# A change to a kernel

A Trainium2 kernel in raw Bass. Each change is traced through the code before it is run; then its result is given, and at the end why.

## The inputs

From the reference program:

~~~python
kernel_name = 'mk_recurrent_d2_jaxref_r8_ce2b8d'
~~~

The reference program's inputs, by name, type and shape:

~~~text
L0_attn_x: float32 [4, 1024, 256]
L0_attn_Wq: float32 [256, 256]
L0_attn_bq: float32 [256]
L0_attn_Bq: float32 [16, 256]
L0_attn_Aq: float32 [256, 16]
L0_attn_Wk: float32 [256, 256]
L0_attn_bk: float32 [256]
L0_attn_Bk: float32 [16, 256]
L0_attn_Ak: float32 [256, 16]
L0_attn_Wv: float32 [256, 256]
L0_attn_bv: float32 [256]
L0_attn_Bv: float32 [16, 256]
L0_attn_Av: float32 [256, 16]
L0_attn_Wo: float32 [256, 256]
L0_attn_bo: float32 [256]
L0_attn_Bo: float32 [16, 256]
L0_attn_Ao: float32 [256, 16]
L0_ffn_gate_w: float32 [32, 256]
L0_ffn_gate_bias: float32 [32]
L0_ffn_fc1_w: float32 [128, 256]
L0_ffn_fc2_w: float32 [256, 128]
L0_ffn_w1: float32 [32, 128, 128]
L0_ffn_w2: float32 [32, 128, 128]
L0_ffn_shared_up_w: float32 [512, 256]
L0_ffn_shared_down_w: float32 [256, 512]
L1_attn_Wq: float32 [2048, 256]
L1_attn_Wk: float32 [2048, 256]
L1_attn_Wv: float32 [2048, 256]
L1_attn_Wo: float32 [256, 2048]
L1_attn_bo: float32 [256]
L1_ffn_w1: float32 [704, 256]
L1_ffn_w2: float32 [704, 256]
L1_ffn_w3: float32 [256, 704]
~~~

## The kernel

This version passes the check below. Parts that the changes do not touch are left out, as marked.

~~~python
from contextlib import ExitStack
import numpy as np
import concourse.bass as bass
from concourse import mybir
F32 = mybir.dt.float32
FR = mybir.dt.float32r
BF16 = mybir.dt.bfloat16
ALU = mybir.AluOpType
ACT = mybir.ActivationFunctionType
AX = mybir.AxisListType
B, L, D = 4, 1024, 256
NTOK = B * L
CH = 512
NCH = NTOK // CH
E = 32
H0, D0 = 16, 16
# ... lines 17 to 19 left out
NP, NQ = 16, 8
# ... lines 21 to 24 left out
        self.e, self.met = e, {}
    def wait_ge(self, sem, value):
        if value > self.met.get(id(sem), 0):
            self.e.wait_ge(sem, value)
            self.met[id(sem)] = value
class Psum:
    def __init__(self, nc, ctx):
        self.ps = ctx.enter_context(nc.psum_tensor("ps", [128, 8, 512], F32))
        self.full = [ctx.enter_context(nc.semaphore(f"bank{i}_full")) for i in range(8)]
        self.free = [ctx.enter_context(nc.semaphore(f"bank{i}_free")) for i in range(8)]
        self.fills, self.frees, self.at, self.need = [0] * 8, [0] * 8, {}, {}
        self.owner = [[(f, 0)] for f in self.free]
    def stage(self):
        self.at, self.need = {}, {}
        return self
    def take(self, step, *banks, fills=True, also=(), by=None):
        i = banks[0]
        self.fills[i] += fills
        self.frees[i] += by is None
        self.at[step] = (i, self.fills[i], self.frees[i])
        self.need[step] = list(dict.fromkeys(f for j in banks for f in self.owner[j]))
        for j in banks:
            self.owner[j] = [by or (self.free[i], self.frees[i]), *also]
    def ap(self, step):
        return self.ps[:, self.at[step][0], :]
    def pair(self, step):
        i = self.at[step][0]
        return self.ps[:, i:i + 2, :]
    def full_sem(self, step):
        return self.full[self.at[step][0]]
    def free_sem(self, step):
        return self.free[self.at[step][0]]
    def filled(self, step):
        i, n, _ = self.at[step]
        return self.full[i], n
    def emptied(self, step):
        i, _, n = self.at[step]
        return self.free[i], n
    def before(self, step):
        return self.need[step][0]
    def all_before(self, step):
        return self.need[step]
def spread(ap, axis, n):
    x = ap.unsqueeze(axis)
    shape = list(x.shape)
    shape[axis] = n
    return x.broadcast_to(shape)
def mm3(e, out, lh, ll, rh, rl, first, last):
    e.matmul(out, lh, rh, start=first, stop=False)
    e.matmul(out, lh, rl, start=False, stop=False)
    return e.matmul(out, ll, rh, start=False, stop=last)
def scope(nc, ctx, tag):
    def sem(name):
        return ctx.enter_context(nc.semaphore(f"{tag}_{name}"))
# ... lines 79 to 84 stand in the diff
    p += [("turn", 0, 0), ("turn", 0, 1), ("gate", 0), ("latent", 0), ("gate_turn", 0), ("groups", 0),
          ("w_shared",), ("w_experts", 0), ("shared", 0, 0), ("chosen", 0), ("shared", 0, 1), ("eight", 0),
          ("shared", 0, 2), ("weigh", 0), ("shared", 0, 3), ("qk", 0, 0), ("qk", 0, 1), ("qk_rest", 0, 0)]
    begun = {0: [("values", 0, 0)], 1: [("qk_rest", 0, 1), ("qk", 0, 2)], 2: [("values", 0, 1), ("w_experts", 1)],
             3: [("qk_rest", 0, 2), ("qk", 0, 3)], 5: [("qk_rest", 0, 3)], 10: [("w_experts", 2)],
             18: [("w_experts", 3)]}
    plan = {0: [("sums",)], 2: [("begin",)], 4: [("turn", 0)], 5: [("turn", 1)], 6: [("gate",)], 7: [("latent",)],
            8: [("gate_turn",)], 9: [("groups",)], 10: [("qk", 0)], 12: [("qk_rest", 0), ("chosen",)],
# ... lines 93 to 98 stand in the diff
            p.append(("load", c + 2))
        p += [("up", c, 0), ("up", c, 1)]
# ... lines 101 to 121 stand in the diff
        rstd = [sb(f"rs{i}", [128, 4]) for i in range(2)]
        xh = [M["xh"][:, :, i * CH:(i + 1) * CH] for i in range(2)]
        xl = [M["xl"][:, :, i * CH:(i + 1) * CH] for i in range(2)]
        aa = [sb(f"aa{i}", [128, 2, CH], FR) for i in range(2)]
        va = sb("va_", [128, 2, H0, 32])
# ... lines 127 to 137 left out
        hs = [sb(f"hs{i}", [128, 4, CH]) for i in range(2)]
        y = [sb(f"yac{i}", [128, 4, 128]) for i in range(2)]
        yT = sb("yT", [128, CH])
# ... lines 141 to 146 left out
        r_f = yT[:, 0:320].rearrange("p (c o) -> p c o", c=2)
        r_s = hs[0][:, 0:2, :]
        r_1 = [hs[i][:, j:j + 2, :].rearrange("p a b -> p (a b)").rearrange("p (e o) -> p e o", e=8)
               for i, j in ((0, 2), (1, 0), (1, 2), (1, 0))]
# ... lines 151 to 159 stand in the diff
                P.take(s, 3 + (s[1] * E + s[2]) % 3)
            elif s[0] == "down":
                P.take(s, 6 + s[2] % 2)
        x_in = [sem(f"x_in{i}") for i in range(2)]
        w_in, b_in, s_in, e_in = sem("w_in"), sem("b_in"), sem("s_in"), sem("e_in")
# ... lines 165 to 171 stand in the diff
        relu_done, sq_ready, hs_ready, sg_ready = sem("relu"), sem("sq"), sem("hs"), sem("sg")
        y_done, dve_done = sem("y"), sem("dve")
        LOW = {"gate": 1, "latent": 2, "bias": 3, "q": 5, "k": 7, "v": 9, "shared": 10, "experts": 11}
        def x_is_used(c):
            return P.filled(("shared", c, 3) if c else ("qk", 0, 3))
        def sync(e):
            w = Waits(e)
            for s in plan:
                k, c = s[0], s[1] if len(s) > 1 else 0
                if k == "load":
                    if c >= 2:
                        w.wait_ge(*P.emptied(("turn", c - 2, 1)))
                    e.dma_start(xt[c % 2][:, :, :], x_t[c]).then_inc(x_in[c % 2], 16)
                elif k == "weights":
                    e.dma_start(M["ident"][:, :], A["ident"]).then_inc(w_in, 16)
# ... lines 187 to 200 left out
                    e.dma_start(M["sdn"][:, :, :], A["sdnT"].rearrange("(c p) o -> p c o", p=128)).then_inc(e_in, 16)
                    e.dma_start(M["fc2"][:, :], A["fc2T"]).then_inc(e_in, 16)
# ... lines 203 to 210 left out
                elif k == "qk_rest":
                    n, h, m = s[2] // 2, s[2] % 2, 4 * c + s[2]
                    w.wait_ge(*P.emptied(("qk", c, s[2])))
                    dst = X["qk"][n, :, h * 128:(h + 1) * 128, c * CH:(c + 1) * CH].rearrange("s p t -> p s t")
                    e.dma_start(dst, aa[m % 2][:, :, :].bitcast(F32)).then_inc(aa_out[m % 2], 16)
                elif k == "values":
                    w.wait_ge(*P.emptied(s))
# ... lines 218 to 233 stand in the diff
                    w.wait_ge(half_set, 1)
                    w.wait_ge(var_ready, c + 1)
                    e.tensor_tensor(rstd[c % 2][:, :], var[c % 2][:, :], M["half"][:, 0:4],
                                    ALU.pow).then_inc(rstd_ready, 1)
        def scalar(e):
            w = Waits(e)
            def high(n, dst, src):
                e.activation(dst, src, ACT.Copy).then_inc(w_high, 1)
            for s in plan:
# ... lines 243 to 307 left out
                elif k == "mix":
                    w.wait_ge(*P.filled(s))
                    if c or s[2]:
                        w.wait_ge(*P.emptied(("mix", c, 0) if s[2] else ("mix", c - 1, 1)))
# ... lines 312 to 323 left out
        def tensor(e):
            w = Waits(e)
            def three(s, n, lo, hi, o, c):
                for k in range(2):
# ... lines 328 to 337 stand in the diff
                             start=True, stop=True).then_inc(P.full_sem(s), 1)
                elif k == "turn":
                    w.wait_ge(w_in, 16 * 13)
# ... lines 341 to 344 left out
                    m.then_inc(P.full_sem(s), 1)
                elif k == "gate":
                    w.wait_ge(*P.emptied(("turn", c, 0)))
                    w.wait_ge(*P.emptied(("turn", c, 1)))
                    w.wait_ge(w_low, LOW["gate"])
                    three(s, "wg", 0, 0, slice(0, 128), c)
                elif k == "gate_turn":
                    w.wait_ge(*P.emptied(("gate", c)))
# ... lines 353 to 373 left out
                elif k == "up":
                    w.wait_ge(*P.emptied(("latent", c)))
                    w.wait_ge(w_low, LOW["experts"] + s[2] // 8)
                    i, j = s[2] // 16, s[2] % 16
                    mm3(e, P.ap(s), M["w1_h"][i][:, j, :], M["w1_l"][i][:, j, :], lh[c % 2][:, :], ll[c % 2][:, :],
                        True, True).then_inc(P.full_sem(s), 1)
                elif k == "down":
# ... lines 381 to 383 left out
                    for i in range(4):
                        m = e.matmul(P.ap(s)[:, i * 128:(i + 1) * 128], sq[d % 4][:, i * 128:(i + 1) * 128],
                                     M["w2"][:, s[2], :], start=True, stop=True)
                    m.then_inc(P.full_sem(s), 1)
                elif k == "tail_turn":
                    w.wait_ge(*P.emptied(("down", c, E - 1)))
# ... lines 390 to 405 stand in the diff
            def mine(ins):
                nonlocal own
                own += 1
                ins.then_inc(dve_done, 1)
                return own
            def low(dst, src, high, n):
                w.wait_ge(w_high, n)
                e.tensor_tensor(dst, src, high.bitcast(F32), ALU.subtract).then_inc(w_low, 1)
            e.memset(M["half"][:, :], -0.5).then_inc(half_set, 1)
            for s in plan:
# ... lines 416 to 440 left out
                    e.tensor_scalar(M["bqk"][:, 0, :], bk[:, 0, :], 0.25, None, ALU.mult)
                    e.tensor_copy(M["bqk"][:, 1, :], bk[:, 1, :]).then_inc(w_low, 1)
                elif k == "w_lora":
                    n, h = c, s[2]
                    dst = folded[n][:, h, :]
# ... lines 446 to 476 left out
                    e.scalar_tensor_tensor(out=aa[m % 2][:, 1, :], in0=P.ap(s), scalar=M["bqk"][:, n, h:h + 1],
                                           in1=aa[m % 2][:, 0, :].bitcast(F32), op0=ALU.add,
                                           op1=ALU.subtract).then_inc(P.free_sem(s), 1)
# ... lines 480 to 554 left out
                elif k == "down":
# ... lines 556 to 558 left out
                    if s[2] == 0 and c >= 2:
                        w.wait_ge(*P.filled(("tail_turn", c - 2)))
                    for i in range(4):
                        o, src = y[c % 2][:, i, :], P.ap(s)[:, i * 128:(i + 1) * 128]
                        by = cw[c % 2][:, i, s[2]:s[2] + 1]
                        if s[2] == 0:
                            m = e.tensor_scalar(o, src, by, None, ALU.mult)
                        else:
# ... lines 567 to 572 stand in the diff
                                    P.ap(s).rearrange("p (i d) -> p i d", d=256), sg[:, :, :],
                                    ALU.mult).then_inc(P.free_sem(s), 1)
        split = {}
# ... lines 576 to 579 left out
        with nc.Block() as block:
            block.sync(sync)
            block.gpsimd(pool)
            block.scalar(scalar)
            block.tensor(tensor)
# ... lines 585 to 608 stand in the diff
        u, h, c = i // 16, i // 8 % 2, i % 8
        if (h, c) == (0, 1) and u + 2 < units:
            p.append(("load", u + 2))
# ... lines 612 to 624 left out
        if c == 7:
            p += [("pv", i, 1), ("evac", i // 8)]
            if u % 4 == 3:
                if i + 1 == 16 * units:
                    p += side
                    side = [("last",)]
                f0 = 8 * (u // 4) + 4 * h
# ... lines 632 to 652 stand in the diff
        plan = first_attention_plan()
        P = M["banks"].stage()
        n_max = n_score = 0
        last = None
        for s in plan:
# ... lines 658 to 666 left out
            elif s[0] == "last":
                last = 0
            elif s[0] in ("rows", "one", "two", "three"):
                if last is None:
                    P.take(s, 2 * (n_max % 2), 2 * (n_max % 2) + 1)
                    n_max += 1
                else:
# ... lines 674 to 687 stand in the diff
        aT = [sb(f"aT{i}", [128, 2, 128]) for i in range(2)]
# ... lines 689 to 735 stand in the diff
                    gx = M["g"][:, n, :]
                    w.wait_ge(*P.emptied(s))
                    e.tensor_tensor(s2[n % 2][:, :], s1[n % 2][:, :], gx, ALU.mult).then_inc(s2_ready, 1)
# ... lines 739 to 741 left out
        def scalar(e):
            w = Waits(e)
            for s in plan:
                k, n = s[0], s[-1]
                if k == "score":
# ... lines 747 to 749 left out
                    for a in range(2):
                        w.wait_ge(*P.filled((*s, a)))
                        e.activation(pt[(4 * i + 2 * j + a) % 12][:, :], P.ap((*s, a)),
                                     ACT.Exp).then_inc(P.free_sem((*s, a)), 1)
                elif k == "evac":
# ... lines 755 to 757 left out
                    if b >= 2:
                        w.wait_ge(*P.filled(("one", 8 * (b - 2) + 7)))
                    e.activation(oT[b % 2][:, g, h * CH:(h + 1) * CH], P.ap(("group", n)),
                                 ACT.Copy).then_inc(P.free_sem(("group", n)), 1)
        def tensor(e):
            w = Waits(e)
            for s in plan:
                k, n = s[0], s[-1]
                if s in P.at:
# ... lines 767 to 787 stand in the diff
                        w.wait_ge(*P.before((*s, a)))
                    for a in range(2):
                        r = slice(64 * a, 64 * a + KX)
                        e.matmul(P.ap((*s, a)), ks[u % 3][r, j, c * 128:(c + 1) * 128], qs[u % 3][r, h, j, :],
                                 start=True, stop=True).then_inc(P.full_sem((*s, a)), 1)
                elif k == "pv":
                    i, half = s[1], s[2]
# ... lines 795 to 806 stand in the diff
                    b, t = n // 8, n % 8
                    w.wait_ge(*P.emptied(("group", 2 * (4 * b + 3) + t // 4)))
                    for g in range(4):
                        m = e.transpose(P.ap(s)[:, g * 128:(g + 1) * 128], oT[b % 2][:, g, t * 128:(t + 1) * 128],
                                        ident[:, :])
                    m.then_inc(P.full_sem(s), 1)
                elif k == "two":
                    w.wait_ge(*P.emptied(("one", n)))
# ... lines 815 to 817 left out
                    m.then_inc(P.full_sem(s), 1)
                elif k == "three":
                    w.wait_ge(*P.emptied(("two", n)))
# ... lines 821 to 823 left out
                    m.then_inc(P.full_sem(s), 1)
        def vector(e):
            w = Waits(e)
# ... lines 827 to 855 stand in the diff
                    if n >= 2:
                        w.wait_ge(*P.filled(("two", n - 2)))
                    e.reciprocal(rc[n % 2][:, :], p[:, :, 16]).then_inc(rc_ready, 1)
                    w.wait_ge(rc_ready, n + 1)
                    e.tensor_tensor(av[n % 2][:, :].rearrange("p (h d) -> p h d", d=16), p[:, :, 0:16],
                                    spread(rc[n % 2][:, :], 2, 16), ALU.mult).then_inc(P.free_sem(s), 1)
                elif k == "two":
# ... lines 863 to 865 left out
                    e.tensor_copy(aT[n % 2][:, :, :],
                                  P.ap(s)[:, 0:256].rearrange("p (k t) -> p k t", k=2)).then_inc(P.free_sem(s), 1)
# ... lines 868 to 892 left out
def gate_network(nc, A, M, X):
    with ExitStack() as ctx:
        sem, sb = scope(nc, ctx, "n")
        ident = M["ident"]
        plan = gate_network_plan()
        order = list(range(2, NCH)) + [0, 1]
        place = {c: i for i, c in enumerate(order)}
        P = M["banks"].stage()
# ... lines 901 to 918 left out
        one = sb("one", [128, 128])
# ... lines 920 to 931 left out
        hl = [sb(f"hdl{i}", [128, 6, CH], FR) for i in range(2)]
# ... lines 933 to 982 left out
                    e.tensor_tensor(rstd[i % 2][:, :], var[i % 2][:, :], M["half"][:, 0:4],
                                    ALU.pow).then_inc(rstd_ready, 1)
# ... lines 985 to 1063 left out
        def vector(e):
# ... lines 1065 to 1076 left out
            for s in plan:
# ... lines 1078 to 1101 left out
                elif k == "quantize":
# ... lines 1103 to 1113 left out
                    for i in range(3):
                        src = raw[i][:, :, :].rearrange("p a b -> p (a b)")
# ... lines 1116 to 1151 left out
def second_attention_plan():
    p, strides = [], []
    late = []
    def work(n):
# ... lines 1156 to 1159 left out
        if n + 1 < NTURN:
            parts = [("q", 0), ("k", 0), ("q", 1), ("k", 1)]
# ... lines 1162 to 1170 left out
        if 2 * m < NTURN:
            for i in range(4):
                slot = 2 * i + 1 if n % NP or n == 0 else 4 + i
# ... lines 1174 to 1230 left out
    for n in range(NTURN):
        b, at = n // NP, n % NP
        last = at == NP - 1
# ... lines 1234 to 1259 left out
    for at in (s - 2, s - 1, s):
# ... lines 1261 to 1267 left out
def second_attention(nc, A, M, X, out):
    with ExitStack() as ctx:
        sem, sb = scope(nc, ctx, "b")
        ps, ident = M["banks"].ps, M["ident"]
        plan, strides = second_attention_plan()
        P = M["banks"].stage()
# ... lines 1274 to 1278 left out
        parts = [0]
        for n, _ in strides:
            parts.append(parts[-1] + (2 if whole(n) else 4))
        sums = [0]
        for n, _ in strides:
            sums.append(sums[-1] + (2 if whole(n) else 8))
        nm_ready = sem("nm")
# ... lines 1286 to 1341 left out
        qk = [qp, [x[:, 64:64 + L] for x in kp]]
        vv = [sb(f"vv{i}", [128, NQ, 256]) for i in range(2)]
        vb = [sb(f"vb{i}", [128, NQ, 128]) for i in range(2)]
        vs = [sb(f"vs{i}", [128, NQ, 64]) for i in range(2)]
# ... lines 1346 to 1350 left out
        nm = [sb(f"nm{i}", [128, 8]) for i in range(4)]
# ... lines 1352 to 1354 left out
        c_in, v_in = sem("c_in"), sem("v_in")
# ... lines 1356 to 1376 left out
        def added_of(s):
            n, x, half = s
# ... lines 1379 to 1389 left out
        def sync(e):
# ... lines 1391 to 1400 left out
            for s in plan:
# ... lines 1402 to 1418 left out
                elif k == "earlier":
# ... lines 1420 to 1424 left out
                    x, at = vb_of(n) % 2, n % 2 * 128
# ... lines 1426 to 1504 left out
        def scalar(e):
            w = Waits(e)
            for s in plan:
# ... lines 1508 to 1540 left out
                elif k == "evac":
                    t, i = strides[n]
                    if not whole(t) or i % 4 == 3:
                        o, half = ("o", t, i // 4), i // 4
# ... lines 1545 to 1551 left out
        def tensor(e):
            w = Waits(e)
            for s in plan:
# ... lines 1555 to 1558 left out
                if k == "proj":
                    x, half, b = s[2], s[3], n // NP
# ... lines 1561 to 1576 left out
                elif k == "first":
                    t, i = strides[n]
                    q, kk = qp[t % 2], kp[t % 2]
                    half, at = i // 4, P.at[s][0]
# ... lines 1581 to 1598 left out
                elif k == "third":
# ... lines 1600 to 1611 left out
                    else:
# ... lines 1613 to 1615 left out
                        for c in range(3):
                            at = 384 * s[2] + 128 * c
                            m = e.transpose(P.ap(f)[:, c * 128:(c + 1) * 128], pp[n % 3][:, at:at + 128], ident[:, :])
                        m.then_inc(P.full_sem(f), 1)
                elif k == "fourth":
# ... lines 1621 to 1626 left out
                    if whole(t):
                        at = slice(i % 4 * 128, (i % 4 + 1) * 128)
# ... lines 1629 to 1653 left out
        def vector(e):
# ... lines 1655 to 1662 left out
            for s in plan:
# ... lines 1664 to 1673 left out
                elif k == "first":
                    t, i = strides[n]
                    at = P.at[s][0]
# ... lines 1677 to 1734 left out
def build(nc, A, out):
    X = {
        "qk": nc.dram_tensor("qk_parts", [2, 2, 256, NTOK], F32).ap(),
        "v": nc.dram_tensor("v_rows", [NTOK, H0 * 32], F32).ap(),
        "xT": nc.dram_tensor("xT_parts", [2, 2, 128, NTOK], F32).ap(),
        "x1": nc.dram_tensor("x1_rows", [NTOK, D], F32).ap(),
        "g2": nc.dram_tensor("g2_rows", [NTOK, D], F32).ap(),
    }
    with ExitStack() as ctx:
        def sb(name, shape, dt=F32):
            return ctx.enter_context(nc.sbuf_tensor(name, shape, dt))
        M = {
            "banks": Psum(nc, ctx),
            "ident": sb("ident", [128, 128]),
# ... lines 1749 to 1783 stand in the diff
    def t(a):
        return np.ascontiguousarray(np.asarray(a).T)
    f = {k: np.asarray(v) for k, v in inputs.items()}
# ... lines 1787 to 1821 left out
    arrays, A = {}, {}
    for name, a in layout(inputs).items():
        arrays[f"in_{name}"] = a
        A[name] = nc.dram_tensor(f"in_{name}", a.shape, mybir.dt.from_np(a.dtype), kind="ExternalInput").ap()
# ... lines 1826 to 1829 left out
~~~

## The check

Each version is built for the chip and then run in the instruction-level simulator with its race detector on. The run must end, and the outputs must be finite and agree with the reference within bounds. A version can fail by a data race, a semaphore race, a deadlock, NaN or inf, wrong values, a read of memory that it has not written, or a refusal by the build. The simulator fills memory that was never written with NaN and refuses most reads of bytes that still belong to an earlier tile. The race detector takes semaphore waits and drains, with what follows from them, as order. Queue order serves between TensorE's matmuls and transposes, except in the row-tile case below; on another engine it does not order a compute instruction's write after an earlier compute instruction's read, whatever the distance. It also counts as data races, when nothing orders them, two engines on one PSUM bank and 32-partition quadrant, reads included; two matmuls from different row tiles of one tiling mode into one bank and quadrant; and two Pool instructions in which different Q7 cores both read or both write the same 16 partitions, the cores being counted from each operand's start partition. A wait on an engine's compute instruction covers its earlier compute instructions. Most reads of SBUF or PSUM bytes last written under another tensor's name are refused, padding included.

## Change 1, to the kernel above

~~~diff
--- before.py
+++ after.py
@@ -79,6 +79,74 @@
     def sb(name, shape, dt=F32):
         return ctx.enter_context(nc.sbuf_tensor(f"{tag}_{name}", shape, dt))
     return sem, sb
+KS, KX = 48, 50
+BEGUN = 20
+def load_unit(e, X, n, q, k, q_in, k_in):
+    b, g = n // 4, n % 4
+    for m, parts in ((1, (0, 0, 1)), (0, (0, 1, 0))):
+        for h in range(2 if m == 0 else 1):
+            for a in range(2):
+                for r in range(3):
+                    rows = slice(64 * a + 16 * r, 64 * a + 16 * r + 16)
+                    src = X["qk"][m, parts[r], g * 64:(g + 1) * 64, b * L:(b + 1) * L].rearrange(
+                        "(p a d) t -> a d p t", p=2, a=2)[a]
+                    if m:
+                        e.dma_start(k[rows, :, :].bitcast(F32), src).then_inc(k_in, 16)
+                    else:
+                        e.dma_start(q[rows, h, :, :].bitcast(F32), src[:, :, h * CH:(h + 1) * CH]).then_inc(q_in[h], 16)
+def load_values(e, X, b, c, v, v_in):
+    r = b * L + c * 128
+    e.dma_start(v.rearrange("p h d -> p (h d)"), X["v"][r:r + 128, :]).then_inc(v_in, 16)
+def load_ones(e, one, k, ones_in):
+    for a in range(2):
+        dst = k[64 * a + KS:64 * a + KX, :, :].rearrange("r j (n t) -> r (j n) t", t=128)
+        e.dma_start(dst.bitcast(F32), spread(one[:, :], 1, 16).bitcast(F32)).then_inc(ones_in, 16)
+def max_matmuls(e, w, P, s, M, qs, ks):
+    n = s[1]
+    u, half, j, t, h = n // 32, n // 16 % 2, n // 8 % 2, n // 2 % 4, n % 2
+    w.wait_ge(M["q_in"][u % 3][half], 96 * (u // 3 + 1))
+    w.wait_ge(M["k_in"][u % 3], 96 * (u // 3 + 1))
+    for a in range(2):
+        r = slice(64 * a, 64 * a + KS)
+        m = e.matmul(P.pair(s)[:, a, :], qs[u % 3][r, half, j, t * 128:(t + 1) * 128],
+                     ks[u % 3][r, j, h * CH:(h + 1) * CH], start=True, stop=True)
+    m.then_inc(P.full_sem(s), 1)
+def take_max(e, w, P, s, M):
+    kh, jt, h = s[1] // 16, s[1] // 2 % 8, s[1] % 2
+    w.wait_ge(*P.filled(s))
+    w.wait_ge(M["nm_ready"], kh - 2)
+    e.tensor_reduce(M["mx"][kh % 3][:, :, jt, h], P.pair(s), AX.X, ALU.max, negate=True).then_inc(P.free_sem(s), 1)
+def join_max(e, w, P, s, M):
+    n = s[1]
+    w.wait_ge(*P.emptied(("max", 16 * n + 15)))
+    if n >= 4:
+        w.wait_ge(*P.filled(("rows", n - 3)))
+    m = M["mx"][n % 3]
+    e.tensor_tensor(M["nm"][n % 3][:, :].rearrange("p (a j) -> p a j", a=2), m[:, :, :, 0], m[:, :, :, 1],
+                    ALU.min).then_inc(M["nm_ready"], 1)
+def turn_rows(e, w, P, s, M):
+    n = s[1]
+    w.wait_ge(M["nm_ready"], n + 1)
+    e.transpose(P.ap(s)[0:16, 0:128], M["nm"][n % 3][:, :], M["ident"][:, :]).then_inc(P.full_sem(s), 1)
+def split_rows(e, w, P, s, M):
+    n = s[1]
+    p, rows = P.ap(s)[0:16, 0:128], M["n2"][n % 2]
+    w.wait_ge(*P.filled(s))
+    if n >= 2:
+        u = (n - 2) // 2
+        w.wait_ge(M["rows_in"][u % 3][n % 2], 64 * (u // 3 + 1))
+    e.tensor_copy(rows[:, 0, :], p).then_inc(M["n2_high"], 1)
+    w.wait_ge(M["n2_high"], n + 1)
+    e.tensor_tensor(rows[:, 1, :], p, rows[:, 0, :].bitcast(F32), ALU.subtract).then_inc(P.free_sem(s), 1)
+def store_rows(e, w, P, s, M, qs):
+    n = s[1]
+    i, h = n // 2 % 3, n % 2
+    w.wait_ge(*P.emptied(s))
+    for a in range(2):
+        for r in range(2):
+            dst = qs[i][64 * a + KS + r:64 * a + KS + r + 1, h, :, :]
+            e.dma_start(dst.rearrange("a p (t q) -> a (p t) q", q=128).bitcast(F32),
+                        M["n2"][n % 2][8 * a:8 * a + 8, r, :].bitcast(F32)).then_inc(M["rows_in"][i][h], 16)
 def first_half_plan():
     p = [("load", 0), ("weights",), ("load", 1), ("sums", 0), ("begin", 0), ("w_first",)]
     p += [("w_lora", n, k) for n in range(4) for k in range(2)]
@@ -93,6 +161,7 @@
             13: [("qk", 1)], 15: [("qk_rest", 1), ("eight",)], 16: [("qk", 2)], 18: [("qk_rest", 2), ("weigh",)],
             19: [("qk", 3)], 20: [("values", 0)], 21: [("qk_rest", 3)], 22: [("shared", 0)], 24: [("shared", 1)],
             26: [("shared", 2)], 28: [("values", 1)], 30: [("shared", 3)]}
+    begin = (19, 21, 23, 25, 27, 29, 30, 31)
     tail = {1: [("tail_turn",)], 3: [("mix", 0)], 5: [("mix", 1)]}
     for c in range(NCH):
         if c + 2 < NCH:
@@ -101,21 +170,42 @@
         for e in range(E):
             if c:
                 p += [(s[0], c - 1, *s[1:]) for s in tail.get(e, [])]
-                if (c, e) == (NCH - 1, 14):
-                    p.append(("ahead",))
+                if c == NCH - 1 and e in (14, 16):
+                    p.append(("ahead", e // 2 - 7))
             else:
                 p += begun.get(e, [])
             if c + 1 < NCH:
                 p += [(s[0], c + 1, *s[1:]) for s in plan.get(e, [])]
             if e + 2 < E:
                 p.append(("up", c, e + 2))
+            if c == NCH - 1 and e in begin:
+                p.append(("max", begin.index(e)))
             p.append(("down", c, e))
-    return p + [("tail_turn", NCH - 1), ("mix", NCH - 1, 0), ("mix", NCH - 1, 1)]
+    last = NCH - 1
+    more = iter(range(len(begin), BEGUN))
+    def maxima(n):
+        for _ in range(n):
+            x = next(more)
+            p.append(("max", x))
+            if x == 15:
+                p.append(("both", 0))
+    maxima(2)
+    p.append(("tail_turn", last))
+    maxima(1)
+    p.append(("mix_part", last, 0, 0))
+    maxima(2)
+    p += [("mix_part", last, 0, 1), ("mix", last, 0)]
+    maxima(2)
+    p.append(("mix_part", last, 1, 0))
+    maxima(2)
+    p += [("mix_part", last, 1, 1), ("rows", 0), ("mix", last, 1)]
+    maxima(3)
+    return p
 def first_half(nc, A, M, X):
     with ExitStack() as ctx:
         sem, sb = scope(nc, ctx, "f")
         ident = M["ident"]
-        xt = [sb(f"xt{i}", [128, 4, 256]) for i in range(2)]
+        xt = [M["xt"][:, i, :, :] for i in range(2)]
         stats = [sb(f"st{i}", [128, 4, 6]) for i in range(2)]
         mv = [sb(f"mv{i}", [128, 4, 2]) for i in range(2)]
         var = [sb(f"va{i}", [128, 4]) for i in range(2)]
@@ -151,9 +241,22 @@
         folded = r_qkv + [M["wo"]]
         plan = first_half_plan()
         P = M["banks"].stage()
-        small = 0
+        small = n_max = 0
+        in_chunk = sum(s[0] == "max" for s in plan[:plan.index(("down", NCH - 1, E - 1))])
         for s in plan:
-            if s[0] in ("w_lora", "turn", "gate", "gate_turn", "latent", "qk", "values", "shared", "tail_turn", "mix"):
+            if s[0] == "max":
+                x = 3 * (n_max % 2) if s[1] >= in_chunk else 0
+                P.take(s, x, x + 1)
+                n_max += 1
+            elif s[0] == "rows":
+                P.take(s, 6)
+            elif s[0] == "mix_part":
+                if s[3] == 0:
+                    P.take(("mix", *s[1:3]), 5 if s[2] == 0 else 2)
+            elif s[0] in ("tail_turn", "mix") and s[1] == NCH - 1:
+                if s[0] == "tail_turn":
+                    P.take(s, 2)
+            elif s[0] in ("w_lora", "turn", "gate", "gate_turn", "latent", "qk", "values", "shared", "tail_turn", "mix"):
                 P.take(s, small % 3)
                 small += 1
             elif s[0] == "up":
@@ -165,7 +268,7 @@
         w1_in = [sem(f"w1_in{i}") for i in range(4)]
         aa_out = [sem(f"aa_out{i}") for i in range(2)]
         va_out = sem("va_out")
-        half_set, ones_set = sem("half_set"), sem("ones_set")
+        half_set, ones_set, one_set = sem("half_set"), sem("ones_set"), sem("one_set")
         var_ready, rstd_ready, xn_ready, xh_ready = sem("var"), sem("rstd"), sem("xn"), sem("xh")
         w_high, w_low, w_scaled = sem("w_high"), sem("w_low"), sem("w_scaled")
         aa_high = sem("aa_high")
@@ -218,16 +321,30 @@
                     dst = X["v"][c * CH + s[2] * 256:c * CH + (s[2] + 1) * 256, :].rearrange("(i p) f -> p i f", p=128)
                     e.dma_start(dst, va[:, :, :, :].rearrange("p i h d -> p i (h d)")).then_inc(va_out, 16)
                 elif k == "ahead":
-                    w.wait_ge(*P.filled(("up", NCH - 1, 15)))
+                    if c == 0:
+                        w.wait_ge(*P.filled(("up", NCH - 1, 15)))
+                    else:
+                        w.wait_ge(*P.filled(("values", NCH - 1, 1)))
+                        w.wait_ge(*P.filled(("shared", NCH - 1, 3)))
                     for i in range(2):
                         w.wait_ge(aa_out[i], 16 * 2 * 2)
-                    load_unit(e, X, 0, M["q0"], M["k0"], M["q0_in"], M["k0_in"])
+                    w.wait_ge(one_set, 1)
+                    load_unit(e, X, c, M["qs"][c], M["ks"][c], M["q_in"][c], M["k_in"][c])
+                    load_ones(e, M["one"], M["ks"][c], M["ones_in"])
+                    if c == 1:
+                        w.wait_ge(*P.filled(("turn", NCH - 1, 1)))
+                        w.wait_ge(va_out, 16 * 2 * 2)
+                        for i in range(4):
+                            load_values(e, X, 0, i, M["v0"][i], M["v0_in"])
+                elif k == "rows":
+                    store_rows(e, w, P, s, M, M["qs"])
             for i in range(2):
                 w.wait_ge(aa_out[i], 16 * 2 * NCH)
             w.wait_ge(va_out, 16 * 2 * NCH)
         def pool(e):
             w = Waits(e)
             e.memset(va[:, :, :, 16:32], 1.0).then_inc(ones_set, 1)
+            e.memset(M["one"][:, :].bitcast(F32), 1.0).then_inc(one_set, 1)
             for s in plan:
                 k, c = s[0], s[1] if len(s) > 1 else 0
                 if k == "sums":
@@ -328,10 +445,17 @@
                     m = mm3(e, P.ap(s), M[f"{n}_h"][:, k, o], M[f"{n}_l"][:, k, o], xh[c % 2][:, k, :],
                             xl[c % 2][:, k, :], k == 0, k == 1)
                 m.then_inc(P.full_sem(s), 1)
+            def mixed(s, i):
+                c, t = s[1], slice((2 * s[2] + i) * 128, (2 * s[2] + i + 1) * 128)
+                o = P.ap(s)[:, i * 256:(i + 1) * 256]
+                for n in range(4):
+                    e.matmul(o, hs[c % 2][:, n, t], M["sdn"][:, n, :], start=n == 0, stop=False)
+                return e.matmul(o, yT[:, t], M["fc2"][:, :], start=False, stop=True)
             for s in plan:
                 k, c = s[0], s[1] if len(s) > 1 else 0
-                if s in P.at:
-                    w.wait_ge(*P.before(s))
+                if s in P.at and not (k == "mix" and c == NCH - 1):
+                    for ready in P.all_before(s):
+                        w.wait_ge(*ready)
                 if k == "w_lora":
                     w.wait_ge(w_in, 16 * 13)
                     e.matmul(P.ap(s)[:, 0:256], lora[0:16, c, s[2] * 128:(s[2] + 1) * 128], lora[0:16, c, 256:512],
@@ -390,16 +514,24 @@
                     for i in range(4):
                         m = e.transpose(P.ap(s)[:, i * 128:(i + 1) * 128], y[c % 2][:, i, :], ident[:, :])
                     m.then_inc(P.full_sem(s), 1)
-                elif k == "mix":
+                elif k == "mix" and c < NCH - 1:
                     w.wait_ge(hs_ready, 4 * (c + 1))
                     w.wait_ge(*P.emptied(("tail_turn", c)))
                     for i in range(2):
-                        t = slice((2 * s[2] + i) * 128, (2 * s[2] + i + 1) * 128)
-                        o = P.ap(s)[:, i * 256:(i + 1) * 256]
-                        for n in range(4):
-                            e.matmul(o, hs[c % 2][:, n, t], M["sdn"][:, n, :], start=n == 0, stop=False)
-                        m = e.matmul(o, yT[:, t], M["fc2"][:, :], start=False, stop=True)
+                        m = mixed(s, i)
                     m.then_inc(P.full_sem(s), 1)
+                elif k == "mix_part":
+                    mix, i = ("mix", c, s[2]), s[3]
+                    w.wait_ge(*P.before(mix))
+                    w.wait_ge(hs_ready, 4 * (c + 1))
+                    w.wait_ge(*P.emptied(("tail_turn", c)))
+                    m = mixed(mix, i)
+                    if i == 1:
+                        m.then_inc(P.full_sem(mix), 1)
+                elif k == "max":
+                    max_matmuls(e, w, P, s, M, M["qs"], M["ks"])
+                elif k == "rows":
+                    turn_rows(e, w, P, s, M)
         def vector(e):
             w = Waits(e)
             own = 0
@@ -567,6 +699,12 @@
                             w.wait_ge(*(P.emptied(("down", c, s[2] - 1)) if i == 3 else (y_done, 3 * (d - 1) + i + 1)))
                             m = e.scalar_tensor_tensor(out=o, in0=src, scalar=by, in1=o, op0=ALU.mult, op1=ALU.add)
                         m.then_inc(P.free_sem(s) if i == 3 else y_done, 1)
+                elif k == "max":
+                    take_max(e, w, P, s, M)
+                elif k == "both":
+                    join_max(e, w, P, s, M)
+                elif k == "rows":
+                    split_rows(e, w, P, s, M)
                 elif k == "mix":
                     w.wait_ge(sg_ready, 2 * c + s[2] + 1)
                     e.tensor_tensor(M["g"][:, 4 * c + 2 * s[2]:4 * c + 2 * s[2] + 2, :],
@@ -585,24 +723,21 @@
             block.vector(vector)
 def first_attention_plan():
     units = 4 * B
-    p = [("load", 0), ("load_v", 0), ("load", 1)]
-    late, emitted = [], 0
+    p = [("load_v", 0)]
+    late, emitted = [], BEGUN
     def ahead(slot):
         nonlocal emitted
         out = []
         while late and late[0][0] <= slot:
             out.append(late.pop(0)[1])
-        n = min(slot + 24, 18 + slot * 10 // 8, 32 * units)
+        n = min(slot + 24, BEGUN + slot * 10 // 8, 32 * units)
         while emitted < n:
             out.append(("max", emitted))
             emitted += 1
             if emitted % 16 == 0:
                 out.append(("both", emitted // 16 - 1))
-                late.append((slot + (1 if slot else 0), ("rows", emitted // 16 - 1)))
+                late.append((slot + (2 if slot < 16 else 3), ("rows", emitted // 16 - 1)))
         return out
-    p += ahead(0)
-    while late:
-        p.append(late.pop(0)[1])
     p += [("score", 0, j) for j in range(2)]
     side = []
     for i in range(16 * units):
@@ -632,21 +767,7 @@
                 for n in range(6):
                     side += [(s, f0 + n - lag) for lag, s in ((2, "three"), (1, "two"), (0, "one")) if 0 <= n - lag < 4]
     return p + side
-def load_unit(e, X, n, q, k, q_in, k_in):
-    b, g = n // 4, n % 4
-    for m, parts in ((1, (0, 0, 1)), (0, (0, 1, 0))):
-        for h in range(2 if m == 0 else 1):
-            for a in range(2):
-                for r in range(3):
-                    rows = slice(64 * a + 16 * r, 64 * a + 16 * r + 16)
-                    src = X["qk"][m, parts[r], g * 64:(g + 1) * 64, b * L:(b + 1) * L].rearrange(
-                        "(p a d) t -> a d p t", p=2, a=2)[a]
-                    if m:
-                        e.dma_start(k[rows, :, :].bitcast(F32), src).then_inc(k_in, 16)
-                    else:
-                        e.dma_start(q[rows, h, :, :].bitcast(F32), src[:, :, h * CH:(h + 1) * CH]).then_inc(q_in[h], 16)
 def first_attention(nc, A, M, X):
-    KS, KX = 48, 50
     with ExitStack() as ctx:
         sem, sb = scope(nc, ctx, "a")
         ident = M["ident"]
@@ -674,14 +795,11 @@
                     P.take(s, last % 8)
                     last += 1
         pv_at = {s[1:]: i + 1 for i, s in enumerate(s for s in plan if s[0] == "pv")}
-        qs = [M["q0"]] + [sb(f"q{i}", [128, 2, 2, CH], FR) for i in range(1, 3)]
-        ks = [M["k0"]] + [sb(f"k{i}", [128, 2, L], FR) for i in range(1, 3)]
-        vs = [sb(f"v{i}", [128, 8, H0, 32]) for i in range(2)]
+        qs = M["qs"] + [sb("q2", [128, 2, 2, CH], FR)]
+        ks = M["ks"] + [sb("k2", [128, 2, L], FR)]
+        va, vb = sb("v0", [128, 4, H0, 32]), sb("v1", [128, 8, H0, 32])
+        vs = [M["v0"] + [va[:, c, :, :] for c in range(4)], [vb[:, c, :, :] for c in range(8)]]
         pt = [sb(f"pt{i}", [128, CH]) for i in range(12)]
-        one = sb("one", [2, 128], FR)
-        mx = [sb(f"mx{i}", [128, 2, 8, 2]) for i in range(3)]
-        nm = [sb(f"nm{i}", [128, 16]) for i in range(3)]
-        n2 = [sb(f"n2{i}", [16, 2, 128], FR) for i in range(2)]
         oT = [sb(f"oT{i}", [128, 4, L]) for i in range(2)]
         rc = [sb(f"rc{i}", [128, 16]) for i in range(2)]
         av = [sb(f"av{i}", [128, 256]) for i in range(2)]
@@ -689,47 +807,33 @@
         s1 = [sb(f"s1{i}", [128, 256]) for i in range(2)]
         s2 = [sb(f"s2{i}", [128, 256]) for i in range(2)]
         xb = [sb(f"xb{i}", [128, 256]) for i in range(3)]
-        q_in = [M["q0_in"]] + [[sem(f"q_in{i}{h}") for h in range(2)] for i in range(1, 3)]
-        k_in = [M["k0_in"]] + [sem(f"k_in{i}") for i in range(1, 3)]
-        rows_in = [[sem(f"rows_in{i}{h}") for h in range(2)] for i in range(3)]
-        v_in = [sem(f"v_in{i}") for i in range(2)]
+        q_in, k_in, rows_in, nm_ready = M["q_in"], M["k_in"], M["rows_in"], M["nm_ready"]
+        v_in = [M["v0_in"], sem("v1_in")]
         xb_in = [sem(f"xb_in{i}") for i in range(3)]
-        one_set, ones_in, nm_ready, n2_high = sem("one_set"), sem("ones_in"), sem("nm"), sem("n2_high")
+        ones_in = [M["ones_in"], M["ones_in"], sem("ones_in2")]
         pv_done, rc_ready, s2_ready, x1_ready = sem("pv"), sem("rc"), sem("s2"), sem("x1")
         def sync(e):
             w = Waits(e)
-            w.wait_ge(one_set, 1)
-            for x in ks:
-                for a in range(2):
-                    dst = x[64 * a + KS:64 * a + KX, :, :].rearrange("r j (n t) -> r (j n) t", t=128)
-                    e.dma_start(dst.bitcast(F32), spread(one[:, :], 1, 16).bitcast(F32)).then_inc(ones_in, 16)
+            load_ones(e, M["one"], ks[2], ones_in[2])
             for s in plan:
                 k, n = s[0], s[-1]
                 if k == "load":
                     i = n % 3
                     if n >= 3:
                         w.wait_ge(*P.filled(("score", 16 * (n - 3) + 15, 1, 1)))
-                    if n:
-                        load_unit(e, X, n, qs[i], ks[i], q_in[i], k_in[i])
+                    load_unit(e, X, n, qs[i], ks[i], q_in[i], k_in[i])
                 elif k == "load_v":
                     if n >= 2:
                         w.wait_ge(pv_done, pv_at[64 * (n - 1) - 1, 1])
-                    e.dma_start(vs[n % 2][:, :, :, :].rearrange("p i h d -> p i (h d)"),
-                                X["v"][n * L:(n + 1) * L, :].rearrange("(i p) f -> p i f", p=128)).then_inc(v_in[n % 2], 16)
+                    for c in range(0 if n else 4, 8):
+                        load_values(e, X, n, c, vs[n % 2][c], v_in[n % 2])
                 elif k == "rows":
-                    i, h = n // 2 % 3, n % 2
-                    w.wait_ge(*P.emptied(s))
-                    for a in range(2):
-                        for r in range(2):
-                            dst = qs[i][64 * a + KS + r:64 * a + KS + r + 1, h, :, :]
-                            e.dma_start(dst.rearrange("a p (t q) -> a (p t) q", q=128).bitcast(F32),
-                                        n2[n % 2][8 * a:8 * a + 8, r, :].bitcast(F32)).then_inc(rows_in[i][h], 16)
+                    store_rows(e, w, P, s, M, qs)
                 elif k == "one":
                     w.wait_ge(x1_ready, n - 2)
                     e.dma_start(xb[n % 3][:, :], A["x"][n * 128:(n + 1) * 128, :]).then_inc(xb_in[n % 3], 16)
         def pool(e):
             w = Waits(e)
-            e.memset(one[:, :].bitcast(F32), 1.0).then_inc(one_set, 1)
             for s in plan:
                 k, n = s[0], s[-1]
                 if k == "three":
@@ -767,21 +871,13 @@
                     for ready in P.all_before(s):
                         w.wait_ge(*ready)
                 if k == "max":
-                    u, half, j, t, h = n // 32, n // 16 % 2, n // 8 % 2, n // 2 % 4, n % 2
-                    w.wait_ge(q_in[u % 3][half], 96 * (u // 3 + 1))
-                    w.wait_ge(k_in[u % 3], 96 * (u // 3 + 1))
-                    for a in range(2):
-                        r = slice(64 * a, 64 * a + KS)
-                        m = e.matmul(P.pair(s)[:, a, :], qs[u % 3][r, half, j, t * 128:(t + 1) * 128],
-                                     ks[u % 3][r, j, h * CH:(h + 1) * CH], start=True, stop=True)
-                    m.then_inc(P.full_sem(s), 1)
+                    max_matmuls(e, w, P, s, M, qs, ks)
                 elif k == "rows":
-                    w.wait_ge(nm_ready, n + 1)
-                    e.transpose(P.ap(s)[0:16, 0:128], nm[n % 3][:, :], ident[:, :]).then_inc(P.full_sem(s), 1)
+                    turn_rows(e, w, P, s, M)
                 elif k == "score":
                     i, j = s[1], s[2]
                     u, h, c = i // 16, i // 8 % 2, i % 8
-                    w.wait_ge(ones_in, 96)
+                    w.wait_ge(ones_in[u % 3], 32 if u % 3 == 2 else 64)
                     w.wait_ge(rows_in[u % 3][h], 64 * (u // 3 + 1))
                     w.wait_ge(k_in[u % 3], 96 * (u // 3 + 1))
                     for a in range(2):
@@ -795,12 +891,12 @@
                     c, group = i % 8, ("group", i // 8)
                     b, g = i // 64, i // 16 % 4
                     x = slice(256 * half, 256 * half + 256)
-                    w.wait_ge(v_in[b % 2], 16 * (b // 2 + 1))
+                    w.wait_ge(v_in[b % 2], 16 * (8 * (b // 2) + c + 1))
                     if c == half == 0:
                         w.wait_ge(*P.before(group))
                     for j in range(4):
                         w.wait_ge(*P.emptied(("score", i, j // 2, j % 2)))
-                        m = e.matmul(P.ap(group)[32 * j:32 * j + 32, x], vs[b % 2][:, c, 4 * g + j, :],
+                        m = e.matmul(P.ap(group)[32 * j:32 * j + 32, x], vs[b % 2][c][:, 4 * g + j, :],
                                      pt[(4 * i + j) % 12][:, x], start=c == half == 0, stop=c == 7 and half == 1)
                     m.then_inc(pv_done, 1)
                 elif k == "one":
@@ -827,29 +923,11 @@
             for s in plan:
                 k, n = s[0], s[-1]
                 if k == "max":
-                    kh, jt, h = n // 16, n // 2 % 8, n % 2
-                    w.wait_ge(*P.filled(s))
-                    w.wait_ge(nm_ready, kh - 2)
-                    e.tensor_reduce(mx[kh % 3][:, :, jt, h], P.pair(s), AX.X, ALU.max,
-                                    negate=True).then_inc(P.free_sem(s), 1)
+                    take_max(e, w, P, s, M)
                 elif k == "both":
-                    w.wait_ge(*P.emptied(("max", 16 * n + 15)))
-                    if n >= 3:
-                        w.wait_ge(*P.filled(("rows", n - 3)))
-                    m = mx[n % 3]
-                    e.tensor_tensor(nm[n % 3][:, :].rearrange("p (a j) -> p a j", a=2), m[:, :, :, 0], m[:, :, :, 1],
-                                    ALU.min).then_inc(nm_ready, 1)
+                    join_max(e, w, P, s, M)
                 elif k == "rows":
-                    i, h = n // 2 % 3, n % 2
-                    p = P.ap(s)[0:16, 0:128]
-                    w.wait_ge(*P.filled(s))
-                    if n >= 2:
-                        u = (n - 2) // 2
-                        w.wait_ge(rows_in[u % 3][h], 64 * (u // 3 + 1))
-                    e.tensor_copy(n2[n % 2][:, 0, :], p).then_inc(n2_high, 1)
-                    w.wait_ge(n2_high, n + 1)
-                    e.tensor_tensor(n2[n % 2][:, 1, :], p, n2[n % 2][:, 0, :].bitcast(F32),
-                                    ALU.subtract).then_inc(P.free_sem(s), 1)
+                    split_rows(e, w, P, s, M)
                 elif k == "one":
                     p = P.ap(s).rearrange("p (h r) -> p h r", r=32)
                     w.wait_ge(*P.filled(s))
@@ -1749,35 +1827,52 @@
             "half": sb("half", [128, 8]),
             "xh": sb("xh", [128, 2, L], FR),
             "xl": sb("xl", [128, 2, L], FR),
-            "q0_in": [ctx.enter_context(nc.semaphore(f"q0_in{i}")) for i in range(2)],
-            "k0_in": ctx.enter_context(nc.semaphore("k0_in")),
+            "q_in": [[ctx.enter_context(nc.semaphore(f"q_in{i}{h}")) for h in range(2)] for i in range(3)],
+            "k_in": [ctx.enter_context(nc.semaphore(f"k_in{i}")) for i in range(3)],
+            "rows_in": [[ctx.enter_context(nc.semaphore(f"rows_in{i}{h}")) for h in range(2)] for i in range(3)],
+            "v0_in": ctx.enter_context(nc.semaphore("v0_in")),
+            "ones_in": ctx.enter_context(nc.semaphore("ones_in")),
+            "nm_ready": ctx.enter_context(nc.semaphore("nm_ready")),
+            "n2_high": ctx.enter_context(nc.semaphore("n2_high")),
             "stored": [ctx.enter_context(nc.semaphore(f"stored{i}")) for i in range(2)],
         }
         with ExitStack() as c0:
             M["g"] = c0.enter_context(nc.sbuf_tensor("g", [128, 32, 256], F32))
             M["wo"] = c0.enter_context(nc.sbuf_tensor("wo", [128, 2, 256], F32))
             M["bob"] = c0.enter_context(nc.sbuf_tensor("bob", [128, 256], F32))
-            for n in "hl":
-                M[f"w1_{n}"] = [c0.enter_context(nc.sbuf_tensor(f"w1_{n}", [128, E // 2, 128], FR))]
-            M["q0"] = M["w1_h"][0][:, :, :].rearrange("p (h j a) b -> p h j (a b)", h=2, j=2)
-            M["k0"] = M["w1_l"][0][:, :, :].rearrange("p (j a) b -> p j (a b)", j=2)
-            with ExitStack() as c1:
-                def sb1(name, shape, dt=F32):
-                    return c1.enter_context(nc.sbuf_tensor(name, shape, dt))
+            with ExitStack() as c2:
                 for n in "hl":
-                    M[f"wqkv_{n}"] = sb1(f"wqkv_{n}", [128, 2, 768], FR)
-                    M[f"wf_{n}"] = sb1(f"wf_{n}", [128, 2, 128], FR)
-                    M[f"wg_{n}"] = sb1(f"wg_{n}", [128, 2, 128], FR)
-                    M[f"ws_{n}"] = sb1(f"ws_{n}", [128, 2, 512], FR)
-                    M[f"w1_{n}"].append(sb1(f"w1b_{n}", [128, E // 2, 128], FR))
-                M["w2"] = sb1("w2", [128, E, 128])
-                M["sdn"] = sb1("sdn", [128, 4, 256])
-                M["fc2"] = sb1("fc2", [128, 256])
-                M["bvb"] = sb1("bvb", [128, 256])
-                M["gbb"] = sb1("gbb", [128, E])
-                M["bqk"] = sb1("bqk", [128, 2, 2])
-                first_half(nc, A, M, X)
-            first_attention(nc, A, M, X)
+                    M[f"w1_{n}"] = [c2.enter_context(nc.sbuf_tensor(f"w1_{n}", [128, E // 2, 128], FR))]
+                wqkv = c2.enter_context(nc.sbuf_tensor("wqkv", [128, 2, 1536], FR))
+                ws = c2.enter_context(nc.sbuf_tensor("ws", [128, 2, L], FR))
+                M["xt"] = c2.enter_context(nc.sbuf_tensor("xt", [128, 2, 4, 256], F32))
+                M["one"] = c2.enter_context(nc.sbuf_tensor("one", [2, 128], FR))
+                M["mx"] = [c2.enter_context(nc.sbuf_tensor(f"mx{i}", [128, 2, 8, 2], F32)) for i in range(3)]
+                M["nm"] = [c2.enter_context(nc.sbuf_tensor(f"nm{i}", [128, 16], F32)) for i in range(3)]
+                M["n2"] = [c2.enter_context(nc.sbuf_tensor(f"n2{i}", [16, 2, 128], FR)) for i in range(2)]
+                for i, n in enumerate("hl"):
+                    M[f"wqkv_{n}"] = wqkv[:, i, :].rearrange("p (c o) -> p c o", c=2)
+                    M[f"ws_{n}"] = ws[:, i, :].rearrange("p (c o) -> p c o", c=2)
+                M["qs"] = [M["w1_h"][0][:, :, :].rearrange("p (h j a) b -> p h j (a b)", h=2, j=2),
+                           wqkv[:, :, 0:L].rearrange("p h (j b) -> p h j b", j=2)]
+                M["ks"] = [M["w1_l"][0][:, :, :].rearrange("p (j a) b -> p j (a b)", j=2), ws[:, :, :]]
+                M["v0"] = [M["xt"][:, c // 2, c % 2 * 2:c % 2 * 2 + 2, :].rearrange("p a b -> p (a b)").rearrange(
+                    "p (h d) -> p h d", h=H0) for c in range(4)]
+                with ExitStack() as c1:
+                    def sb1(name, shape, dt=F32):
+                        return c1.enter_context(nc.sbuf_tensor(name, shape, dt))
+                    for n in "hl":
+                        M[f"wf_{n}"] = sb1(f"wf_{n}", [128, 2, 128], FR)
+                        M[f"wg_{n}"] = sb1(f"wg_{n}", [128, 2, 128], FR)
+                        M[f"w1_{n}"].append(sb1(f"w1b_{n}", [128, E // 2, 128], FR))
+                    M["w2"] = sb1("w2", [128, E, 128])
+                    M["sdn"] = sb1("sdn", [128, 4, 256])
+                    M["fc2"] = sb1("fc2", [128, 256])
+                    M["bvb"] = sb1("bvb", [128, 256])
+                    M["gbb"] = sb1("gbb", [128, E])
+                    M["bqk"] = sb1("bqk", [128, 2, 2])
+                    first_half(nc, A, M, X)
+                first_attention(nc, A, M, X)
             gate_network(nc, A, M, X)
         second_attention(nc, A, M, X, out)
 def layout(inputs):
~~~

### Trace

**Step 1. Hunks in order.**
- `join_max` guards with `n >= 4` instead of 3.
- `first_half` takes `xt` from `M` and places max on bank pairs 0/1 and 3/4, rows on 6, the last mixes on 5 and 2.
- Sync `ahead` loads units 0 and 1, the ones rows, and four value chunks.
- Pool sets `one`; the PE and Vector gain the max branches.
- `first_attention_plan` starts from `BEGUN`. `ones_in` is split, and values become per-chunk DMAs with a per-chunk wait on `v_in`.
- `build` places `xt`, `wqkv`, `ws`, `one`, `mx`, `nm`, `n2` and the semaphores in the outer scope.

**Step 2. Are unit 0's and unit 1's destinations free when loaded?**
Unit 0 goes into `w1_h[0]` and `w1_l[0]`. Sync waits `P.filled(("up", NCH - 1, 15))`, the last user of `[0]`, since `s[2] // 16` is 1 from expert 16. Unit 1 goes into `wqkv` and `ws`, after `filled(("values", 7, 1))` and `filled(("shared", 7, 3))`. These matmuls are issued during chunk 6, after chunk 7's qk steps, and the skill's TensorE page has matmuls complete in program order. The DRAM source is batch 0, chunks 0 and 1; `aa_out[i]` at 64 is four DMAs on each parity, exactly those chunks. Both destinations are free.

**Step 3. Views and names.**
`wqkv[:, :, 0:L]` becomes [128,2,2,512], and `ws` is [128,2,1024]. Each stays under one tensor name. Max reads rows 64a to 64a+47, all filled by the three 16-row pieces per half; rows 48 and 49 come from `load_ones` and `store_rows`. Value chunk c views `xt` as [128,512], then [128,16,32]. `filled(("turn", 7, 1))` follows the PE's last read of `xt`, as far as the printed lines show. Nothing unwritten is read here.

**Step 4. PSUM banks at the end of the first half.**
`in_chunk` is 8, as e=31's max precedes `down 31`. Max 0–7 use banks 0,1, with the small steps of chunk 6's tail finished in the plan by e=5. Max 8 uses 0,1, and max 9 uses 3,4, waiting on the owners of both: up 31 (255 % 3 = 0, bank 3) and up 29 (253 % 3 = 1, bank 4). Bank 5 was up 30's, and `P.before(mix)` is its release. Bank 2 passes from chunk 6's last user to `tail_turn` to `mix 1`. Rows 0 takes bank 6 after down 30. `all_before` is walked for the pairs. No conflict appears.

**Step 5. Can the order of the engines deadlock?**
Max 0 at e=19 needs unit 0's q and k, issued at e=14. Vector takes max n before `down e`; the PE issues them in that same plan order. `both 0` follows max 15, and rows 0 follows `both 0`. The last `mix` does nothing on the PE, since `mix_part` already filled it. Score 0 needs rows 0, whose store is issued before the first half ends. The slots that bring rows 1 are partly in unseen lines; 20 + 10 * 10 // 8 = 32 puts max 31 at slot 10. No cycle is visible.

**Step 6. `join_max` with n = 3.**
`nm[0]` is rewritten while rows 0 was its reader. Rows 0 ran in the first half, and Vector waited `filled(("rows", 0))` in `split_rows` there. The dropped wait would name a step absent from this stage's `at`. For n = 4 the wait on rows 1 is kept. `mx[kh % 3]` keeps its `nm_ready` wait, and `n2[0]` at n = 2 waits `rows_in[0][0]` at 64. All covered.

**Step 7. `ones_in`.**
Units 0 and 1 share one semaphore: four DMAs, 64 in all. Score waits 64, the whole total, even when it needs only one unit. Unit slot 2 has its own semaphore, two DMAs, total 32. Every wait asks for all increments in flight, so it cannot be met by the wrong ones.

**Step 8. Does `v_in` keep that property?**
The old code was one DMA per batch. Now
`for c in range(0 if n else 4, 8): load_values(e, X, n, c, vs[n % 2][c], v_in[n % 2])`
issues DMAs back to back, each adding 16 to the same semaphore, with no wait between. The reader waits
`w.wait_ge(v_in[b % 2], 16 * (8 * (b // 2) + c + 1))`.

First trip, b = 0, c = 0: the wait is for 16. Chunks 0–3 were issued in the first half on `v0_in`, and the printed end of sync waits only for `aa_out` and `va_out`. Chunks 4–7 follow on the same semaphore. Increments of chunk 1 can help reach 16 while chunk 0 is still partly missing.

Middle trip, b = 1, c = 3: the wait is for 64, with eight DMAs in flight on `v1_in` totalling 128. Any mixture of partial increments from chunks 0–7 may reach 64. Only c = 7, at 128, counts all eight.

Last batch, b = 3: v1 starts from 128, c = 0 waits for 144, and again eight are outstanding.

**Step 9. Does the common issuing queue close this?**
No. The skill's DMA page says completion is not FIFO per issuing engine, and that two DMAs in flight on one semaphore let an intermediate threshold pass early; it recorded stale partitions from exactly that. The other printed waits agree: `q_in`, `k_in` and `rows_in` wait for whole groups of 96, 96 and 64, and `w1_in` has four semaphores for its parts. The PE has no other wait on `v0_in` or `v1_in` for chunk c of the values, so in batch 0 nothing restores the order.

**Step 10. Remaining places.**
`va_out` at 64 for the value source is sound if the single `va` buffer serialises its stores; the lines that refill it are left out. On space, `xt` (8 KiB), `wqkv` and `ws` mostly trade against removed q1, k1 and half of v0. The total cannot be formed from the printed lines. New operands keep their engines: tensor_reduce reads PSUM and transposes write PSUM.

**Step 11. Weighing.**
The plan, banks and aliasing hold in the printed code. The partial `v_in` waits do not: in batch 0, for c below 7, increments of different DMAs can satisfy the same threshold. The underlying danger is a stale read by the pv matmul, but the defect shows as a wait that different increments can meet, so a semaphore race is forecast ahead of a plain data race.

Verdict before the run: it fails with a semaphore race (chance of passing: 14 in 100).

### Result

The version failed with a semaphore race.

~~~text
SemaphoreRace: PE (I-12383) waits for semaphore $131 v0_in >= 16, which can be met by SP (I-234) (incremented it to 16) and also by SP (I-9377) (incremented it to 128): on hardware the wait may pass after either.
~~~

## Trying a fix

Step 8 found it: PE's I-12383 waits for `v0_in` >= 16, chunk 0's threshold; SP's I-234 reaches 16 and SP's I-9377 reaches 128, the eighth DMA. The reader must wait for a batch's whole 128. `v1_in` shares the line, so one edit mends both.

~~~diff
--- before.py
+++ after.py
@@ -892,5 +892,5 @@
                     b, g = i // 64, i // 16 % 4
                     x = slice(256 * half, 256 * half + 256)
-                    w.wait_ge(v_in[b % 2], 16 * (8 * (b // 2) + c + 1))
+                    w.wait_ge(v_in[b % 2], 16 * 8 * (b // 2 + 1))
                     if c == half == 0:
                         w.wait_ge(*P.before(group))
~~~

Batches 0 and 1 wait for 128, batches 2 and 3 for 256, which counts every DMA outstanding on that semaphore. The next load into either set waits on `pv_done` for the old batch's last `pv`, so its increments follow the wait. No semaphore or space is added, and all eight DMAs are issued without needing a `pv`. The main risk is a hidden fault in the moved maxima or aliased buffers. Chance of passing: 85 in 100.

The patched version passed the check.

The run confirms that whole-batch counts on `v0_in` and `v1_in` remove the race; the patched version was not run on a chip. The patch cures the fault but orders more than needed: chunk 0's `pv` now waits for chunks 4–7, so the change's per-chunk start is given up. "The reader must wait for a batch's whole 128" is too strong: a semaphore for each chunk would also tie each wait to its own DMA (not run). "all eight DMAs are issued without needing a `pv`" does not hold for batches 2 and 3: `if n >= 2:` waits on `pv_done` for an earlier batch's last `pv`.

## Why change 1 failed

For a wait for at least a count of equal DMA increments, as here, an increment that the wait did not count is safe only if it is ordered after the wait or after the increments that were counted. The later chunks' increments were neither. The Trainium skill's page "DMA: Bandwidth & Descriptors" says that completion is not FIFO per issuing engine. Before the change each batch was one DMA, with the refill behind `pv_done`. A chip could be harmed too: that page records stale partitions from this pattern, so `pv` could read old bytes of a chunk (not run).

The trace in hindsight. Step 8 decided it, with step 9 closing the way out through queue order; both hold. Recounted: thresholds 16, 64 and 144, totals of 128 for eight chunks, 96 for `q_in` and `k_in`, 64 for `rows_in` and for the shared `ones_in`; banks 3 and 4 for ups 31 and 29; max 31 at slot 10. The patched version settles, for the check, the doubts over aliasing, bank hand-over, the dropped `join_max` wait and space, since the repair leaves those lines alone. Steps 3, 5 and 10 rested partly on left-out lines: the other readers of `xt`, the slots of rows 1, and the refill of `va`. No second fault showed.

To carry over. When one DMA is split into several that share a semaphore, check that every increment that a wait does not count is ordered after that wait or after the increments that it counts. Where neither holds, a threshold counting only the first few is not tied to those DMAs, even on one issuing queue.
